# A change to a kernel

A Trainium2 kernel in raw Bass. Each change is traced through the code before it is run; then its result is given, and at the end why.

## The inputs

From the reference program:

~~~python
kernel_name = 'mk_dlrm_tower_d1_rec_r8_82cdd1'
~~~

The reference program's inputs, by name, type and shape:

~~~text
r_dense_x: float32 [2048, 128]
ids: int32 [2048, 26]
tbl_0: float32 [1250, 128]
tbl_1: float32 [1250, 128]
tbl_2: float32 [1250, 128]
tbl_3: float32 [12500, 128]
tbl_4: float32 [1250, 128]
tbl_5: float32 [12500, 128]
tbl_6: float32 [1000, 128]
tbl_7: float32 [125000, 128]
tbl_8: float32 [12500, 128]
tbl_9: float32 [12500, 128]
tbl_10: float32 [12500, 128]
tbl_11: float32 [1000, 128]
tbl_12: float32 [1000, 128]
tbl_13: float32 [1250, 128]
tbl_14: float32 [1000, 128]
tbl_15: float32 [1000, 128]
tbl_16: float32 [12500, 128]
tbl_17: float32 [1000, 128]
tbl_18: float32 [12500, 128]
tbl_19: float32 [12500, 128]
tbl_20: float32 [1250, 128]
tbl_21: float32 [1000, 128]
tbl_22: float32 [1250, 128]
tbl_23: float32 [1250, 128]
tbl_24: float32 [1000, 128]
tbl_25: float32 [1000, 128]
W_top1: float32 [479, 512]
b_top1: float32 [512]
W_top2: float32 [512, 256]
b_top2: float32 [256]
W_top3: float32 [256, 1]
~~~

## The kernel

This version passes the check below. Lines that stand in the diff are not repeated here, as marked.

~~~python
from contextlib import ExitStack
import concourse.bass as bass
import numpy as np
from concourse import mybir
B, D, F = 2048, 128, 27
SIZES = [1250, 1250, 1250, 12500, 1250, 12500, 1000, 125000, 12500, 12500, 12500, 1000, 1000,
         1250, 1000, 1000, 12500, 1000, 12500, 12500, 1250, 1000, 1250, 1250, 1000, 1000]
P = 128
NB, TL, Q, G = 8, 2, 4, 32
C = B // NB
ROWS = 125
NT = 10
RESIDENT = sorted(range(26), key=lambda f: SIZES[f])[:NT]
# ... lines 14 to 20 stand in the diff
STAGES, UNIT = 5, 8 * D
TABLE_UNITS = [(j, c, min(8, CHUNKS[j] - c)) for j in range(NT) for c in range(0, CHUNKS[j], 8)]
UNITS_UPTO = [sum(1 for u in TABLE_UNITS if u[0] <= j) for j in range(NT)]
NU = len(TABLE_UNITS)
W_UNITS = 3
IDB = 5
H1, H2 = 512, 256
PAIRS = F * (F - 1) // 2
# ... lines 29 to 34 stand in the diff
    return flat
def w1_order():
    def row(a, b):
# ... lines 38 to 45 stand in the diff
    with ExitStack() as ctx:
        def sb(name, shape, dt=fp32):
            return ctx.enter_context(nc.sbuf_tensor(name, shape, dt))
        def ps(name, shape, dt=fp32):
            return ctx.enter_context(nc.psum_tensor(name, shape, dt))
        def sem(name):
            return ctx.enter_context(nc.semaphore(name))
        ident = sb("ident", [P, P])
        ones = sb("ones", [P, 1])
        rowid = {n: sb(f"rowid{n}", [P, n]) for n in sorted(set(CHUNKS))}
        ids_all = sb("ids_all", [P, NB, TL, NG], i32)
# ... lines 57 to 63 stand in the diff
        zc = sb("zc", [P, F, TL * G])
# ... lines 65 to 111 stand in the diff
        unit_loaded = [sem(f"unit_loaded{i}") for i in range(STAGES)]
        weights_loaded = sem("weights_loaded")
        hi_ready = sem("hi_ready")
        lo_ready = sem("lo_ready")
        onehot_ready = sem("onehot_ready")
        onehot_used = sem("onehot_used")
        picked_copied = sem("picked_copied")
        rows_transposed, transposed_copied = sem("rows_transposed"), sem("transposed_copied")
        products_ready, products_copied = sem("products_ready"), sem("products_copied")
        dense_hi_ready, dense_lo_ready = sem("dense_hi_ready"), sem("dense_lo_ready")
        z_hi_ready, z_lo_ready = ([sem(f"{n}{k}") for k in range(ZC)] for n in ("z_hi_ready", "z_lo_ready"))
# ... lines 123 to 129 stand in the diff
        l3_full, y_ready = sem("l3_full"), sem("y_ready")
        y_stored = sem("y_stored")
        PAIR = NT // 2
        TU = (NG + 3) // 4
        TSIZE = [min(4, NG - 4 * u) for u in range(TU)]
        GS = 16
# ... lines 136 to 163 stand in the diff
        @block.sync
        def _(sp):
            def load_dense(b):
                sp.dma_start(dense_x[:, :], dense_t[:, bass.ds(b * C, C)]).then_inc(dense_loaded, 16)
            def load_idb(b, j):
                sp.dma_start(idb[:, j % IDB, :], col_ids[j, bass.ds(b * C, C)].partition_broadcast(P)).then_inc(idb_loaded[j % IDB], 16)
            def stage_free(i):
                if i >= STAGES:
                    sp.wait_ge(hi_ready, i - STAGES + 1)
                    sp.wait_ge(lo_ready, i - STAGES + 1)
            def load_unit(i):
                j, c, n = TABLE_UNITS[i]
                stage_free(i)
                src = tables[RESIDENT[j]].rearrange("(p c) d -> p (c d)", c=CHUNKS[j])
                for rows_ in (slice(0, 112), slice(112, ROWS)):
                    sp.dma_start(stage[rows_, i % STAGES, 0:n * D],
                                 src[rows_, c * D:(c + n) * D]).then_inc(unit_loaded[i % STAGES], 16)
            sp.dma_start(ids_all[:, 0, :, :], row_ids[:, 0]).then_inc(ids0_loaded, 16)
            load_idb(0, 0)
            load_unit(0)
            for j in range(1, IDB):
                load_idb(0, j)
                load_unit(j)
            load_dense(0)
            sp.dma_start(ids_all[:, 1:NB, :, :], row_ids[:, 1:NB]).then_inc(ids_loaded, 16)
# ... lines 189 to 209 stand in the diff
                sp.dma_start(y[bass.ds(b * C, C), :].rearrange("s o -> o s"), ys[:, :]).then_inc(y_stored, 16)
            def exchange(b):
# ... lines 212 to 217 stand in the diff
                    sp.wait_ge(products_copied, g_use(b, t, GU - 1) + 1)
                    first, n = (t * G, G) if last_block(b) else (0, TL * G)
                    for q in range(Q):
                        c = q * TL * G + first
                        sp.dma_start(scratch.rearrange("(i j) c -> i j c", j=F)[:, :, c:c + n],
                                     zc[32 * q:32 * q + F, :, first:first + n]).then_inc(scratch_written, 16)
                sp.wait_ge(scratch_written, (b + (TL if last_block(b) else 1)) * Q * 16)
                base = scratch[0:1, :].offset
                for k in range(ZC):
                    n = min(ZI, F - 1 - ZI * k)
                    src = bass.AP(scratch.tensor, base + (28 * ZI * k + 1) * C, [[28 * C, n], [C, ZD], [1, C]])
                    sp.dma_start(z[0:n * ZD, k, :], src).then_inc(z_loaded[k], 16)
                src = bass.AP(scratch.tensor, base + 14 * C, [[28 * C, ZD], [1, C]])
# ... lines 231 to 241 stand in the diff
                sp.wait_ge(dense_hi_ready, b)
                sp.wait_ge(dense_lo_ready, b)
                load_dense(b)
            early_idb(1)
            next_dense(1)
            exchange(0)
            with sp.Fori(1, NB - 1) as b:
                late_idb(b)
                early_idb(b + 1)
                next_dense(b + 1)
                exchange(b)
                store_y(b - 1)
            late_idb(NB - 1)
            exchange(NB - 1)
            store_y(NB - 2)
            store_y(NB - 1)
            sp.wait_ge(y_stored, NB * 16)
        @block.gpsimd
        def _(pool):
            def gather(b, t):
                for k, f in enumerate(GATHERED):
                    if k % 4 == 0 and b > 0:
                        pool.wait_ge(rows_transposed, (b - 1) * TL * TU + t * TU + k // 4 + 1)
                    pool.indirect_dma_start(
                        out=rows[:, t, k, :], out_offset=None, in_=tables[f],
                        in_offset=bass.IndirectOffsetOnAxis(ap=ids_all[:, b, t, k:k + 1], axis=0),
                    ).then_inc(gathered[t][k // 4], 16)
            pool.memset(ident[:, :], 0.0).then_inc(memset_done, 1)
            for n in rowid:
                pool.iota(rowid[n][:, :], pattern=[[1, n]], base=0, channel_multiplier=n,
                          allow_small_or_imprecise_dtypes=True).then_inc(consts_ready, 1)
            pool.wait_ge(memset_done, 1)
            pool.affine_select(out=ident[:, :], in_=ident[:, :], compare_op=ALU.not_equal, fill=1.0,
                               base=0, pattern=[[-1, P]], channel_multiplier=1).then_inc(consts_ready, 1)
            pool.wait_ge(ids0_loaded, 16)
            for t in range(TL):
                gather(0, t)
            pool.wait_ge(ids_loaded, 16)
            for b in range(1, NB):
                for t in range(TL):
                    gather(b, t)
        @block.tensor
        def _(pe):
            def pick_rows(b, j):
                if j == 0 and not early(b, 1):
                    pe.wait_ge(picked_copied, b * PAIR)
                if j == 0 and not early(b, 2):
                    pe.wait_ge(y_ready, b - 1)
                if j % 2 == 0 and j >= 4:
                    pe.wait_ge(picked_copied, b * PAIR + j // 2 - 1)
                if early(b, 1):
# ... lines 293 to 304 stand in the diff
                if not early(n, 2):
                    pe.wait_ge(transposed_copied, n - 1)
                for f in range(4 * u, 4 * u + TSIZE[u]):
# ... lines 308 to 376 stand in the diff
                                                start=(i == 0), stop=(i == H2 // P - 1))
                else:
                    pe.wait_ge(terms_ready, b + 1)
                    nc.tensor.matmul(l3_bank[:, 0:C], ones_r[:, :], terms_lo[:, :], start=True, stop=False)
                    last = nc.tensor.matmul(l3_bank[:, 0:C], ones_r[:, :], terms_hi[:, :], start=False, stop=True)
                last.then_inc(l3_full, 1)
            pe.wait_ge(banks_cleared, len(gram))
# ... lines 384 to 422 stand in the diff
                    last = nc.scalar.copy(out, src[:, :, :, t, :, :])
                last.then_inc(picked_copied, 1)
            def copy_transposed(b, t, u):
                act.wait_ge(rows_transposed, (b * TL + t) * TU + u + 1)
                nf = TSIZE[u]
                nc.scalar.copy(feature(t, NT + 4 * u, nf),
                               ring_t[(t * TU + u) % 2][:, 0:nf * P].rearrange("d (f s e) -> d f s e", f=nf, e=2)).then_inc(transposed_copied, 1)
            def table_hi(i):
                j, c, n = TABLE_UNITS[i]
                act.wait_ge(unit_loaded[i % STAGES], 32 * (i // STAGES + 1))
                nc.scalar.copy(tab_hi[0:ROWS, FIRST[j] + c:FIRST[j] + c + n, :].rearrange("p c d -> p (c d)"),
                               stage[0:ROWS, i % STAGES, 0:n * D]).then_inc(hi_ready, 1)
            def weight_hi(part):
                i = NU + part
# ... lines 437 to 459 stand in the diff
                for k in range(ZC):
                    act.wait_ge(z_loaded[k], (b + 1) * ZDMAS[k] * 16)
                    nc.scalar.copy(z_hi[0:ZROWS, k, :], z[0:ZROWS, k, :]).then_inc(z_hi_ready[k], 1)
            def round_dense(b):
                act.wait_ge(dense_loaded, (b + 1) * 16)
# ... lines 465 to 479 stand in the diff
                if not early(b, 1):
                    act.wait_ge(y_stored, b * 16)
                nc.scalar.copy(ys[0:1, :], l3_bank[:, 0:C]).then_inc(y_ready, 1)
            def copy_dense(b):
                act.wait_ge(dense_loaded, (b + 1) * 16)
                if not early(b, 1):
                    act.wait_ge(products_ready, b * TL * GU)
# ... lines 487 to 505 stand in the diff
                    step(0, i - 1)
            round_dense(0)
# ... lines 508 to 549 stand in the diff
                                        ALU.subtract).then_inc(dense_lo_ready, 1)
            def round_z(b, k):
                dve.wait_ge(z_loaded[k], (b + 1) * ZDMAS[k] * 16)
                nc.vector.tensor_copy(z_hi[0:ZROWS, k, :], z[0:ZROWS, k, :]).then_inc(z_hi_ready[k], 1)
            def z_rest(b, k):
# ... lines 555 to 570 stand in the diff
                dve.wait_ge(h2_scaled, b + 1)
                nc.vector.scalar_tensor_tensor(h2[:, 0, :], h2[:, 1, :], w3s[:, 1:2], h2[:, 0, :],
                                               ALU.mult, ALU.add).then_inc(h2_summed, 1)
                dve.wait_ge(h2_summed, b + 1)
                nc.vector.tensor_copy(terms_hi[:, :], h2[:, 0, :]).then_inc(terms_hi_ready, 1)
                dve.wait_ge(terms_hi_ready, b + 1)
                nc.vector.tensor_tensor(terms_lo[:, :], h2[:, 0, :], terms_hi[:, :].bitcast(fp32),
                                        ALU.subtract).then_inc(terms_ready, 1)
            def table_lo(i):
                j, c, n = TABLE_UNITS[i]
                dve.wait_ge(hi_ready, i + 1)
                hi, lo = (x[0:ROWS, FIRST[j] + c:FIRST[j] + c + n, :].rearrange("p c d -> p (c d)") for x in (tab_hi, tab_lo))
                nc.vector.tensor_tensor(lo, stage[0:ROWS, i % STAGES, 0:n * D], hi.bitcast(fp32), ALU.subtract).then_inc(lo_ready, 1)
            def weight_lo(part):
                i = NU + part
# ... lines 586 to 592 stand in the diff
                    w2_parts = (x[:, :, :].rearrange("p k n -> p (k n)") for x in (w2_lo, w2_hi))
                    last = nc.vector.tensor_tensor(next(w2_parts), stage[:, i % STAGES, :], next(w2_parts).bitcast(fp32), ALU.subtract)
                last.then_inc(lo_ready, 1)
            for bank in gram:
                nc.vector.memset(bank[:, :], 0.0).then_inc(banks_cleared, 1)
            nc.vector.memset(ones[:, :], 1.0).then_inc(ones_set, 1)
# ... lines 599 to 604 stand in the diff
                table_lo(i)
                if 1 <= i < NT:
                    compare_table(0, i)
# ... lines 608 to 642 stand in the diff
    nc = _bacc.Bacc("TRN2", target_bir_lowering=False, num_devices=1)
    arrays, args = {}, {}
    def give(name, a):
        a = np.ascontiguousarray(a)
        arrays[f"in_{name}"] = a
        args[name] = nc.dram_tensor(f"in_{name}", a.shape, mybir.dt.from_np(a.dtype), kind="ExternalInput").ap()
        return args[name]
    tables = [give(f"tbl_{f}", inputs[f"tbl_{f}"]) for f in range(26)]
    dense_t = give("r_dense_x", np.asarray(inputs["r_dense_x"]).T)
# ... lines 652 to 661 stand in the diff
~~~

## The check

Each version is built for the chip and then run in the instruction-level simulator with its race detector on. The run must end, and the outputs must be finite and agree with the reference within bounds. A version can fail by a data race, a semaphore race, a deadlock, NaN or inf, wrong values, a read of memory that it has not written, or a refusal by the build. The simulator fills memory that was never written with NaN and refuses most reads of bytes that still belong to an earlier tile.

## Change 1, to the kernel above

~~~diff
--- before.py
+++ after.py
@@ -14,7 +14,7 @@
 CHUNKS = [SIZES[f] // ROWS for f in RESIDENT]
 FIRST = [sum(CHUNKS[:j]) for j in range(NT + 1)]
 KCH = FIRST[NT]
-SLOTS = 16
+WIDE = 4
 GATHERED = [f for f in range(26) if f not in RESIDENT]
 NG = len(GATHERED)
 ORDER = RESIDENT + GATHERED + [26]
@@ -29,6 +29,7 @@
 ZI, ZD = 9, 13
 ZROWS = ZI * ZD
 ZC = PAIRS // ZROWS
+KROWS = [ZROWS] * (ZC - 1) + [ZROWS + 1, D]
 def pair_rows():
     flat = [28 * i + d for i in range(F - 1) for d in range(1, ZD + 1)]
     flat += [28 * i + 14 for i in range(PAIRS - len(flat))]
@@ -38,8 +39,8 @@
         a, b = min(a, b), max(a, b)
         return a * (F - 1) - a * (a - 1) // 2 + b - a - 1
     rows = [row(ORDER[r // F], ORDER[r % F]) for r in pair_rows()]
-    return np.array(rows + list(range(PAIRS, PAIRS + D)))
-def build(nc, dense_t, row_ids, col_ids, tables, w1, b1, w2, b2, w3, y):
+    return np.array(rows)
+def build(nc, dense_t, row_ids, col_ids, tables, w1, w2, b2, w3, y):
     fp32, f32r, i32 = mybir.dt.float32, mybir.dt.float32r, mybir.dt.int32
     ALU, ACT = mybir.AluOpType, mybir.ActivationFunctionType
     scratch = nc.dram_tensor("scratch", (F * F, C), fp32, kind="Internal").ap()
@@ -57,7 +58,7 @@
         idb = sb("idb", [P, IDB, C], i32)
         tab_hi = sb("tab_hi", [P, KCH, D], f32r)
         tab_lo = sb("tab_lo", [P, KCH, D], f32r)
-        onehot = sb("onehot", [P, SLOTS, C], f32r)
+        onehot = sb("onehot", [P, 18, C], f32r)
         rows = sb("rows", [P, TL, NG, D])
         dense_x = sb("dense_x", [P, C])
         et = sb("et", [P, TL, P // 2, F, 2])
@@ -65,47 +66,47 @@
         shared = nc.sbuf_base
         z = sb("z", [P, ZC, C])
         z_hi, z_lo = (sb(n, [P, ZC, C], f32r) for n in ("z_hi", "z_lo"))
-        h1 = sb("h1", [P, 2, C])
         h1_hi, h1_lo = (sb(n, [P, H1 // P, C], f32r) for n in ("h1_hi", "h1_lo"))
         h2 = sb("h2", [P, H2 // P, C])
+        terms_hi, terms_lo = (sb(n, [P, C], f32r) for n in ("terms_hi", "terms_lo"))
         stage = nc.alloc_sbuf_tensor_at("stage", [P, STAGES, UNIT], fp32, offset=shared)
         dense_hi, dense_lo = (sb(n, [P, C], f32r) for n in ("dense_hi", "dense_lo"))
         w1_hi, w1_lo = (sb(n, [P, ZC + 1, H1], f32r) for n in ("w1_hi", "w1_lo"))
         w2_hi, w2_lo = (sb(n, [P, H1 // P, H2], f32r) for n in ("w2_hi", "w2_lo"))
         w3s = sb("w3s", [P, H2 // P])
-        b1s = sb("b1s", [P, H1 // P])
         b2s = sb("b2s", [P, H2 // P])
-        terms_hi, terms_lo = (sb(n, [P, C], f32r) for n in ("terms_hi", "terms_lo"))
         ones_r = sb("ones_r", [P, 1], f32r)
         ys = sb("ys", [1, C])
         ring_t = [ps(f"ring_t{i}", [P, 512]) for i in range(2)]
         ring_m = [ps(f"ring_m{i}", [P, 512]) for i in range(2)]
-        gram = [ps(f"gram{i}", [P, 512]) for i in range(4)]
+        gram = [ps(f"gram{i}", [P, 512]) for i in range(2)]
+        mlp = ps("mlp", [P, 512])
+        numbers = ps("numbers", [P, sum(rowid), WIDE])
         l3_bank = ring_m[0][0:1, :]
-        def g_bank(k):
-            return gram[k]
         def last_block(b):
             return isinstance(b, int) and b == NB - 1
         L1_UNITS, L2_UNITS = H1 // P, H2 // P
-        def h1_parts(b):
-            return [[o] for o in range(L1_UNITS)] if at_end(b) else [[0, 1], [2, 3]]
-        def at_end(b):
-            return isinstance(b, int) and b >= NB - 2
         def l1_out(b, o):
-            if at_end(b):
-                banks = [g_bank(2), g_bank(3), *ring_t] if last_block(b) else [*ring_t, *ring_m]
-                return banks[o][:, 0:C]
-            return g_bank(2 + o // 2)[:, (o % 2) * C:(o % 2 + 1) * C]
+            banks = [*gram, *ring_t] if last_block(b) else [*gram, *gram]
+            return banks[o][:, 0:C]
         def l2_out(b, o):
-            if at_end(b):
-                banks = [ring_m[1], g_bank(0)] if last_block(b) else [g_bank(0), g_bank(1)]
-                return banks[o][:, 0:C]
-            return ring_m[1][:, o * C:(o + 1) * C]
+            if last_block(b):
+                return [ring_m[1], mlp][o][:, 0:C]
+            return mlp[:, o * C:(o + 1) * C]
+        def unit_slots(i):
+            j, c, n = TABLE_UNITS[i]
+            first = 16 if c else 8 * (j % 2)
+            return onehot[0:ROWS, first:first + n, :]
+        def unit_used_before(b, i):
+            if i >= 2 and i < NT:
+                return b * NU + i - 1
+            return (b - 1) * NU + (i if i >= NT else NT - 2 + i) + 1
         def feature(t, slot, n=1):
             return et[:, t, :, slot:slot + n, :].rearrange("d s f e -> d f s e")
         memset_done = sem("memset_done")
         consts_ready = sem("consts_ready")
         banks_cleared, ones_rounded = sem("banks_cleared"), sem("ones_rounded")
+        numbers_ready, bias_row_ready = sem("numbers_ready"), sem("bias_row_ready")
         ids0_loaded, ids_loaded = sem("ids0_loaded"), sem("ids_loaded")
         idb_loaded = [sem(f"idb_loaded{i}") for i in range(IDB)]
         dense_loaded, dense_copied = sem("dense_loaded"), sem("dense_copied")
@@ -123,7 +124,7 @@
         h1_hi_ready, h1_lo_ready = sem("h1_hi_ready"), sem("h1_lo_ready")
         scratch_written = sem("scratch_written")
         z_loaded = [sem(f"z_loaded{k}") for k in range(ZC)]
-        l1_full, h1_ready = sem("l1_full"), sem("h1_ready")
+        l1_full = sem("l1_full")
         ones_set, h2_summed, terms_hi_ready = sem("ones_set"), sem("h2_summed"), sem("terms_hi_ready")
         h2_scaled, terms_ready = sem("h2_scaled"), sem("terms_ready")
         l2_full, h2_ready = sem("l2_full"), sem("h2_ready")
@@ -136,28 +137,17 @@
         GU = G // GS
         ZDMAS = [1, 1, 2]
         STEPS = NT
-        L1_STEP = 7
+        L1_STEP, Z_STEP = 6, 5
+        TURNS = {1: (0, 0), 2: (0, 1), 3: (0, 2), 4: (0, 3), 5: (1, 0), 6: (1, 1), 7: (1, 2), 8: (1, 3)}
         gathered = [[sem(f"gathered{t}_{u}") for u in range(TU)] for t in range(TL)]
         def transposed(b, t):
             return (b * TL + t + 1) * TU
-        def picked_before_mlp_ends(b):
-            return NB * PAIR if isinstance(b, int) else (b + 2) * PAIR
         def g_use(b, t, u):
             return b * (TL * GU) + t * GU + u
         def early(n, depth):
             return isinstance(n, int) and n < depth
-        def mlp_inside(b):
-            return not (early(b, 1) or last_block(b))
-        def onehot_free(b, k):
-            if k >= SLOTS:
-                return b * KCH + k - SLOTS + 1
-            return (b - 1) * KCH + range(k, KCH, SLOTS)[-1] + 1
-        def turns0(j):
-            return {3: [0], 5: [1], 7: [2], 9: [3]}.get(j, [])
-        def turns1(t, u):
-            return {(0, 1): [0, 1], (1, 0): [2, 3]}.get((t, u), [])
         def products_in(t, u):
-            return g_bank(2 * t + u)[:, 0:GS * F].rearrange("p (s j) -> p j s", j=F)
+            return gram[u][:, 0:GS * F].rearrange("p (s j) -> p j s", j=F)
         def products_out(t, u):
             return zc[:, :, t * G + GS * u:t * G + GS * (u + 1)]
         block = ctx.enter_context(nc.Block())
@@ -189,21 +179,22 @@
             for i in range(IDB, NU):
                 load_unit(i)
                 if i < NT:
-                    sp.wait_ge(onehot_ready, FIRST[i - IDB + 1])
+                    sp.wait_ge(onehot_ready, UNITS_UPTO[i - IDB])
                     load_idb(0, i)
+            row = 0
             for i in (NU, NU + 1):
                 stage_free(i)
                 for k in (2 * (i - NU), 2 * (i - NU) + 1):
-                    n = ZROWS if k < ZC else D
+                    n = KROWS[k]
                     sp.dma_start(stage[0:n, i % STAGES, (k % 2) * H1:(k % 2 + 1) * H1],
-                                 w1[k * ZROWS:k * ZROWS + n]).then_inc(unit_loaded[i % STAGES], 16)
+                                 w1[row:row + n]).then_inc(unit_loaded[i % STAGES], 16)
+                    row += n
             i = NU + 2
             stage_free(i)
             for k in range(2):
                 sp.dma_start(stage[:, i % STAGES, k * 2 * H2:(k + 1) * 2 * H2].rearrange("p (k n) -> p k n", n=H2),
                              w2.rearrange("(k p) n -> p k n", p=P)[:, 2 * k:2 * k + 2, :]).then_inc(unit_loaded[i % STAGES], 16)
             sp.dma_start(w3s[:, :], w3).then_inc(weights_loaded, 16)
-            sp.dma_start(b1s[:, :], b1).then_inc(weights_loaded, 16)
             sp.dma_start(b2s[:, :], b2).then_inc(weights_loaded, 16)
             def store_y(b):
                 sp.wait_ge(y_ready, b + 1)
@@ -212,6 +203,7 @@
                 if early(b, 1):
                     sp.wait_ge(hi_ready, NU + W_UNITS)
                     sp.wait_ge(lo_ready, NU + W_UNITS)
+                    sp.wait_ge(bias_row_ready, 2)
                 else:
                     sp.wait_ge(z_lo_ready[ZC - 1], b)
                 for t in range(TL) if last_block(b) else [TL - 1]:
@@ -231,11 +223,11 @@
                 sp.dma_start(z[ZROWS - ZD:ZROWS, ZC - 1, :], src).then_inc(z_loaded[ZC - 1], 16)
             def early_idb(b):
                 for j in range(IDB):
-                    sp.wait_ge(onehot_ready, (b - 1) * KCH + FIRST[NT - IDB + j + 1])
+                    sp.wait_ge(onehot_ready, (b - 1) * NU + UNITS_UPTO[NT - IDB + j])
                     load_idb(b, j)
             def late_idb(b):
                 for j in range(IDB, NT):
-                    sp.wait_ge(onehot_ready, b * KCH + FIRST[j - IDB + 1])
+                    sp.wait_ge(onehot_ready, b * NU + UNITS_UPTO[j - IDB])
                     load_idb(b, j)
             def next_dense(b):
                 sp.wait_ge(dense_copied, b)
@@ -293,12 +285,16 @@
                     pe.wait_ge(hi_ready, UNITS_UPTO[j])
                     pe.wait_ge(lo_ready, UNITS_UPTO[j])
                 out = ring_m[(j // 2) % 2][:, (j % 2) * C:(j % 2 + 1) * C]
-                for k in range(FIRST[j], FIRST[j + 1]):
-                    pe.wait_ge(onehot_ready, b * KCH + k + 1)
-                    chosen = onehot[0:ROWS, k % SLOTS, :]
-                    nc.tensor.matmul(out, tab_hi[0:ROWS, k, :], chosen, start=(k == FIRST[j]), stop=False)
-                    nc.tensor.matmul(out, tab_lo[0:ROWS, k, :], chosen,
-                                     start=False, stop=(k == FIRST[j + 1] - 1)).then_inc(onehot_used, 1)
+                for i, (unit, c, n) in enumerate(TABLE_UNITS):
+                    if unit != j:
+                        continue
+                    pe.wait_ge(onehot_ready, b * NU + i + 1)
+                    chosen = unit_slots(i)
+                    for k in range(c, c + n):
+                        nc.tensor.matmul(out, tab_hi[0:ROWS, FIRST[j] + k, :], chosen[:, k - c, :], start=(k == 0), stop=False)
+                        last = nc.tensor.matmul(out, tab_lo[0:ROWS, FIRST[j] + k, :], chosen[:, k - c, :],
+                                                start=False, stop=(k == CHUNKS[j] - 1))
+                    last.then_inc(onehot_used, 1)
             def transpose_rows(b, t, u):
                 pe.wait_ge(gathered[t][u], (b + 1) * TSIZE[u] * 16)
                 n = (b * TL + t) * TU + u
@@ -308,69 +304,59 @@
                     last = nc.tensor.transpose(ring_t[(t * TU + u) % 2][:, (f % 4) * P:(f % 4 + 1) * P],
                                                rows[:, t, f, :], ident[:, :])
                 last.then_inc(rows_transposed, 1)
-            def products(b, t):
-                if t == 0:
-                    pe.wait_ge(transposed_copied, transposed(b, 0))
+            def products(b, t, u):
+                pe.wait_ge(transposed_copied, transposed(b, t))
+                if (t, u) == (0, 0):
                     pe.wait_ge(picked_copied, (b + 1) * PAIR)
                     pe.wait_ge(dense_copied, b + 1)
-                for u in range(GU):
-                    for v in turns1(t, u):
-                        transpose_rows(b, 1, v)
-                    if t == 1 and u == 0:
-                        pe.wait_ge(transposed_copied, transposed(b, 1))
-                    if not early(b, 1):
-                        pe.wait_ge(products_copied, g_use(b - 1, t, u) + 1)
-                    if mlp_inside(b):
-                        if (t, u) == (0, 1):
-                            layer2(b - 1)
-                        if (t, u) == (1, 0):
-                            pe.wait_ge(h1_ready, b * L1_UNITS)
-                            layer3(b - 1)
-                    for k in range(GS):
-                        for q in range(Q):
-                            s = q * G + GS * u + k
-                            one = et[:, t, s // 2, :, s % 2]
-                            last = nc.tensor.matmul(g_bank(2 * t + u)[32 * q:32 * q + F, k * F:(k + 1) * F],
-                                                    one, one[:, 0:F], start=True, stop=True)
-                    last.then_inc(products_ready, 1)
+                if t == 1:
+                    pe.wait_ge(products_copied, g_use(b, 0, u) + 1)
+                elif not early(b, 1):
+                    pe.wait_ge(products_copied, g_use(b - 1, 1, u) + 1)
+                    pe.wait_ge(h1_lo_ready, (b - 1) * L1_UNITS + 3 + u)
+                for k in range(GS):
+                    for q in range(Q):
+                        s = q * G + GS * u + k
+                        one = et[:, t, s // 2, :, s % 2]
+                        last = nc.tensor.matmul(gram[u][32 * q:32 * q + F, k * F:(k + 1) * F],
+                                                one, one[:, 0:F], start=True, stop=True)
+                last.then_inc(products_ready, 1)
             def times(out, w_hi, w_lo, x_hi, x_lo, start, stop):
                 nc.tensor.matmul(out, w_hi, x_lo, start=start, stop=False)
                 nc.tensor.matmul(out, w_lo, x_hi, start=False, stop=False)
                 return nc.tensor.matmul(out, w_hi, x_hi, start=False, stop=stop)
             def wait_for_layer1(b):
                 pe.wait_ge(lo_ready, NU + W_UNITS)
+                pe.wait_ge(bias_row_ready, 2)
                 pe.wait_ge(dense_lo_ready, b + 1)
-                if isinstance(b, int) and b == NB - 2:
-                    pe.wait_ge(transposed_copied, transposed(NB - 1, TL - 1))
-                else:
-                    pe.wait_ge(products_copied, (b + 1) * TL * GU)
+                pe.wait_ge(products_copied, (b + 1) * TL * GU)
             def layer1(b, o, i):
                 k = (i - 1) % (ZC + 1)
-                n, cols = ZROWS if k < ZC else D, slice(o * P, (o + 1) * P)
+                n, cols = KROWS[k], slice(o * P, (o + 1) * P)
                 if o == 0 and k < ZC:
                     pe.wait_ge(z_lo_ready[k], b + 1)
+                if o >= 2 and i == 0 and not last_block(b):
+                    pe.wait_ge(h1_lo_ready, b * L1_UNITS + o - 1)
                 x_hi, x_lo = (z_hi[0:n, k, :], z_lo[0:n, k, :]) if k < ZC else (dense_hi[:, :], dense_lo[:, :])
                 last = times(l1_out(b, o), w1_hi[0:n, k, cols], w1_lo[0:n, k, cols], x_hi, x_lo, i == 0, i == ZC)
                 if i == ZC:
                     last.then_inc(l1_full, 1)
             def layer2(b):
-                pe.wait_ge(picked_copied, picked_before_mlp_ends(b))
-                if at_end(b):
-                    pe.wait_ge(products_copied, NB * TL * GU)
                 terms = [(o, i) for o in range(H2 // P) for i in range(H1 // P)]
-                if at_end(b):
+                if last_block(b):
                     terms.sort(key=lambda term: term[1])
-                ends = {part[0]: part[-1] for part in h1_parts(b)}
+                elif not early(b, 1):
+                    pe.wait_ge(h2_ready, b * L2_UNITS)
                 for o, i in terms:
-                    if o == 0 and i in ends:
-                        pe.wait_ge(h1_lo_ready, b * L1_UNITS + ends[i] + 1)
+                    if o == 0:
+                        pe.wait_ge(h1_lo_ready, b * L1_UNITS + i + 1)
                     cols = slice(o * P, (o + 1) * P)
                     last = times(l2_out(b, o), w2_hi[:, i, cols], w2_lo[:, i, cols],
                                  h1_hi[:, i, :], h1_lo[:, i, :], i == 0, i == H1 // P - 1)
                     if i == H1 // P - 1:
                         last.then_inc(l2_full, 1)
             def layer3(b):
-                if isinstance(b, int):
+                if last_block(b):
                     for i in range(H2 // P):
                         pe.wait_ge(h2_ready, b * L2_UNITS + i + 1)
                         last = nc.tensor.matmul(l3_bank[:, 0:C], w3s[:, i:i + 1], h2[:, i, :],
@@ -384,39 +370,39 @@
             pe.wait_ge(ones_rounded, 1)
             pe.wait_ge(consts_ready, 1 + len(rowid))
             def one_block(b):
+                behind = not early(b, 1)
                 for j in range(STEPS):
-                    for u in turns0(j):
-                        transpose_rows(b, 0, u)
+                    if j in TURNS:
+                        transpose_rows(b, *TURNS[j])
                     pick_rows(b, j)
-                    if j in (L1_STEP, L1_STEP + 1) and mlp_inside(b):
+                    if behind and j >= L1_STEP:
                         if j == L1_STEP:
                             wait_for_layer1(b - 1)
-                        for o in (2 * (j - L1_STEP), 2 * (j - L1_STEP) + 1):
-                            for i in range(ZC + 1):
-                                layer1(b - 1, o, i)
-                for t in range(TL):
-                    products(b, t)
+                        for i in range(ZC + 1):
+                            layer1(b - 1, j - L1_STEP, i)
+                products(b, 0, 0)
+                if behind:
+                    layer2(b - 1)
+                products(b, 0, 1)
+                products(b, 1, 0)
+                if behind:
+                    layer3(b - 1)
+                products(b, 1, 1)
             one_block(0)
-            pe.wait_ge(weights_loaded, 3 * 16)
+            pe.wait_ge(weights_loaded, 2 * 16)
             with pe.Fori(1, NB - 1) as b:
                 one_block(b)
             one_block(NB - 1)
-            wait_for_layer1(NB - 2)
-            for o in range(H1 // P):
-                for i in range(ZC + 1):
-                    layer1(NB - 2, o, i)
-            layer2(NB - 2)
             wait_for_layer1(NB - 1)
             for i in range(ZC + 1):
                 for o in range(H1 // P):
                     layer1(NB - 1, o, i)
-            layer3(NB - 2)
             layer2(NB - 1)
             layer3(NB - 1)
         @block.scalar
         def _(act):
             def copy_picked(b, jj):
-                act.wait_ge(onehot_used, b * KCH + FIRST[2 * jj + 2])
+                act.wait_ge(onehot_used, b * NU + UNITS_UPTO[2 * jj + 1])
                 src = ring_m[jj % 2][:, :].rearrange("d (h q t g e) -> d h q t g e", h=2, q=Q, t=TL, e=2)
                 for t in range(TL):
                     out = et[:, t, :, 2 * jj:2 * jj + 2, :].rearrange("d (q g) f e -> d f q g e", q=Q)
@@ -437,23 +423,16 @@
                 act.wait_ge(unit_loaded[i % STAGES], 32 * (i // STAGES + 1))
                 if part < 2:
                     for c in (2 * part, 2 * part + 1):
-                        n = ZROWS if c < ZC else D
+                        n = KROWS[c]
                         last = nc.scalar.copy(w1_hi[0:n, c, :], stage[0:n, i % STAGES, (c % 2) * H1:(c % 2 + 1) * H1])
                 else:
                     last = nc.scalar.copy(w2_hi[:, :, :].rearrange("p k n -> p (k n)"), stage[:, i % STAGES, :])
                 last.then_inc(hi_ready, 1)
-            def copy_products(b, t):
-                if t == 0 and not early(b, 1):
+            def copy_products(b, t, u):
+                if (t, u) == (0, 0) and not early(b, 1):
                     act.wait_ge(scratch_written, b * Q * 16)
-                for u in range(GU):
-                    for v in turns1(t, u):
-                        copy_transposed(b, 1, v)
-                    if (t, u) == (0, 1) and mlp_inside(b):
-                        relu2(b - 1)
-                    if (t, u) == (1, 0) and mlp_inside(b):
-                        copy_y(b - 1)
-                    act.wait_ge(products_ready, g_use(b, t, u) + 1)
-                    nc.scalar.copy(products_out(t, u), products_in(t, u)).then_inc(products_copied, 1)
+                act.wait_ge(products_ready, g_use(b, t, u) + 1)
+                nc.scalar.copy(products_out(t, u), products_in(t, u)).then_inc(products_copied, 1)
             def round_z(b):
                 if not early(b, 1):
                     act.wait_ge(l1_full, b * L1_UNITS)
@@ -465,15 +444,14 @@
                 if not early(b, 1):
                     act.wait_ge(l1_full, b * L1_UNITS)
                 nc.scalar.copy(dense_hi[:, :], dense_x[:, :]).then_inc(dense_hi_ready, 1)
-            def relu1(b, part):
-                act.wait_ge(l1_full, b * L1_UNITS + part[-1] + 1)
-                if not (part[0] == 0 and early(b, 1)):
-                    act.wait_ge(h1_lo_ready, b * L1_UNITS + part[-1] + 1 - 2)
-                for o in part:
-                    nc.scalar.activation(h1[:, o % 2, :], l1_out(b, o), ACT.Relu, bias=b1s[:, o:o + 1]).then_inc(h1_ready, 1)
+            def relu1(b, o):
+                act.wait_ge(l1_full, b * L1_UNITS + o + 1)
+                if o == 0 and not early(b, 1):
+                    act.wait_ge(l2_full, b * L2_UNITS)
+                nc.scalar.activation(h1_hi[:, o, :], l1_out(b, o), ACT.Relu).then_inc(h1_hi_ready, 1)
             def relu2(b):
                 for o in range(L2_UNITS):
-                    act.wait_ge(l2_full, b * L2_UNITS + (o + 1 if at_end(b) else L2_UNITS))
+                    act.wait_ge(l2_full, b * L2_UNITS + (o + 1 if last_block(b) else L2_UNITS))
                     nc.scalar.activation(h2[:, o, :], l2_out(b, o), ACT.Relu, bias=b2s[:, o:o + 1]).then_inc(h2_ready, 1)
             def copy_y(b):
                 act.wait_ge(l3_full, b + 1)
@@ -487,19 +465,30 @@
                 nc.scalar.copy(et[:, :, :, F - 1, :].rearrange("d t (q g) e -> d q t g e", q=Q),
                                dense_x[:, :].rearrange("d (q t g e) -> d q t g e", q=Q, t=TL, e=2)).then_inc(dense_copied, 1)
             def step(b, j):
+                behind = not early(b, 1)
+                if j > L1_STEP and behind:
+                    relu1(b - 1, j - L1_STEP - 1)
                 if j == 2:
                     copy_dense(b)
-                for u in turns0(j):
-                    copy_transposed(b, 0, u)
-                if j == L1_STEP - 1 and not early(b, 1):
+                if j in TURNS:
+                    copy_transposed(b, *TURNS[j])
+                if j == Z_STEP and behind:
                     round_z(b - 1)
-                if j == L1_STEP + 1 and mlp_inside(b):
-                    relu1(b - 1, [0, 1])
-                if j == L1_STEP + 2 and mlp_inside(b):
-                    relu1(b - 1, [2, 3])
-                    round_dense(b)
                 if j % 2 == 1:
                     copy_picked(b, j // 2)
+            def finish(b):
+                behind = not early(b, 1)
+                if behind:
+                    relu1(b - 1, L1_UNITS - 1)
+                    round_dense(b)
+                copy_products(b, 0, 0)
+                if behind:
+                    relu2(b - 1)
+                copy_products(b, 0, 1)
+                copy_products(b, 1, 0)
+                if behind:
+                    copy_y(b - 1)
+                copy_products(b, 1, 1)
             for i in range(NU):
                 table_hi(i)
                 if 1 <= i <= NT - 1:
@@ -508,42 +497,37 @@
             step(0, NT - 1)
             for part in range(W_UNITS):
                 weight_hi(part)
-            for t in range(TL):
-                copy_products(0, t)
-            act.wait_ge(weights_loaded, 3 * 16)
-            def rest_of_block(b):
+            finish(0)
+            act.wait_ge(weights_loaded, 2 * 16)
+            with act.Fori(1, NB - 1) as b:
                 for j in range(STEPS):
                     step(b, j)
-                for t in range(TL):
-                    copy_products(b, t)
-            with act.Fori(1, NB - 1) as b:
-                rest_of_block(b)
-            rest_of_block(NB - 1)
-            for b in (NB - 2, NB - 1):
-                for part in h1_parts(b):
-                    relu1(b, part)
-                if b == NB - 1:
-                    copy_y(NB - 2)
-                relu2(b)
+                finish(b)
+            for j in range(STEPS):
+                step(NB - 1, j)
+            finish(NB - 1)
+            for o in range(L1_UNITS):
+                relu1(NB - 1, o)
+            relu2(NB - 1)
             copy_y(NB - 1)
         @block.vector
         def _(dve):
-            def compare(b, k):
-                j = next(j for j in range(NT) if k < FIRST[j + 1])
-                if k == FIRST[j]:
+            def compare(b, i):
+                j, c, n = TABLE_UNITS[i]
+                if c == 0:
                     dve.wait_ge(idb_loaded[j % IDB], (b * (NT // IDB) + j // IDB + 1) * 16)
-                if k >= SLOTS or not early(b, 1):
-                    dve.wait_ge(onehot_used, onehot_free(b, k))
-                c = k - FIRST[j]
-                nc.vector.tensor_scalar(onehot[0:ROWS, k % SLOTS, :], idb[0:ROWS, j % IDB, :],
-                                        rowid[CHUNKS[j]][0:ROWS, c:c + 1], None, ALU.is_equal).then_inc(onehot_ready, 1)
+                if 2 <= i < NT or not early(b, 1):
+                    dve.wait_ge(onehot_used, unit_used_before(b, i))
+                first = sum(m for m in rowid if m < CHUNKS[j]) + c
+                shape = [ROWS, n, C // WIDE, WIDE]
+                ids = idb[0:ROWS, j % IDB, :].rearrange("p (o s r) -> p o s r", o=1, r=WIDE).broadcast_to(shape)
+                row = numbers[0:ROWS, first:first + n, :].unsqueeze(2).broadcast_to(shape)
+                nc.vector.tensor_tensor(unit_slots(i).rearrange("p n (s r) -> p n s r", r=WIDE), ids, row,
+                                        ALU.is_equal).then_inc(onehot_ready, 1)
             def compare_table(b, j):
-                for k in range(FIRST[j], FIRST[j + 1]):
-                    compare(b, k)
-            def round_dense(b):
-                dve.wait_ge(dense_loaded, (b + 1) * 16)
-                dve.wait_ge(l1_full, b * L1_UNITS)
-                nc.vector.tensor_copy(dense_hi[:, :], dense_x[:, :]).then_inc(dense_hi_ready, 1)
+                for i in range(NU):
+                    if TABLE_UNITS[i][0] == j:
+                        compare(b, i)
             def dense_rest(b):
                 dve.wait_ge(dense_hi_ready, b + 1)
                 nc.vector.tensor_tensor(dense_lo[:, :], dense_x[:, :], dense_hi[:, :].bitcast(fp32),
@@ -555,16 +539,10 @@
                 dve.wait_ge(z_hi_ready[k], b + 1)
                 nc.vector.tensor_tensor(z_lo[0:ZROWS, k, :], z[0:ZROWS, k, :], z_hi[0:ZROWS, k, :].bitcast(fp32),
                                         ALU.subtract).then_inc(z_lo_ready[k], 1)
-            def split_h1(b, part):
-                dve.wait_ge(h1_ready, b * L1_UNITS + part[-1] + 1)
-                if part[0] == 0 and not early(b, 1):
-                    dve.wait_ge(l2_full, b * L2_UNITS)
-                first, n = part[0], len(part)
-                src = h1[:, first % 2:first % 2 + n, :].rearrange("p k c -> p (k c)")
-                hi, lo = (x[:, first:first + n, :].rearrange("p k c -> p (k c)") for x in (h1_hi, h1_lo))
-                nc.vector.tensor_copy(hi, src).then_inc(h1_hi_ready, n)
-                dve.wait_ge(h1_hi_ready, b * L1_UNITS + part[-1] + 1)
-                nc.vector.tensor_tensor(lo, src, hi.bitcast(fp32), ALU.subtract).then_inc(h1_lo_ready, n)
+            def h1_rest(b, o):
+                dve.wait_ge(h1_hi_ready, b * L1_UNITS + o + 1)
+                nc.vector.scalar_tensor_tensor(h1_lo[:, o, :], l1_out(b, o), 0.0, h1_hi[:, o, :].bitcast(fp32),
+                                               ALU.max, ALU.subtract).then_inc(h1_lo_ready, 1)
             def layer3_terms(b):
                 dve.wait_ge(h2_ready, (b + 1) * L2_UNITS)
                 nc.vector.tensor_scalar(h2[:, 0, :], h2[:, 0, :], w3s[:, 0:1], None, ALU.mult).then_inc(h2_scaled, 1)
@@ -586,7 +564,7 @@
                 dve.wait_ge(hi_ready, i + 1)
                 if part < 2:
                     for c in (2 * part, 2 * part + 1):
-                        n = ZROWS if c < ZC else D
+                        n = KROWS[c]
                         last = nc.vector.tensor_tensor(w1_lo[0:n, c, :], stage[0:n, i % STAGES, (c % 2) * H1:(c % 2 + 1) * H1],
                                                        w1_hi[0:n, c, :].bitcast(fp32), ALU.subtract)
                 else:
@@ -599,6 +577,11 @@
             dve.wait_ge(ones_set, 1)
             nc.vector.tensor_copy(ones_r[:, :], ones[:, :]).then_inc(ones_rounded, 1)
             dve.wait_ge(consts_ready, 1 + len(rowid))
+            for n in rowid:
+                first = sum(m for m in rowid if m < n)
+                nc.vector.tensor_copy(numbers[:, first:first + n, :],
+                                      rowid[n][:, :].unsqueeze(2).broadcast_to([P, n, WIDE])).then_inc(numbers_ready, 1)
+            dve.wait_ge(numbers_ready, len(rowid))
             for i in range(NU):
                 if i == 0:
                     compare_table(0, 0)
@@ -608,35 +591,35 @@
             dense_rest(0)
             for part in range(W_UNITS):
                 weight_lo(part)
-            for k in range(SLOTS):
-                compare(1, k)
+            nc.vector.memset(z_hi[:, ZC - 1, :].bitcast(fp32), 1.0).then_inc(bias_row_ready, 1)
+            nc.vector.memset(z_lo[:, ZC - 1, :].bitcast(fp32), 0.0).then_inc(bias_row_ready, 1)
+            compare_table(1, 0)
+            compare_table(1, 1)
             def rest_of_block(b, ahead):
                 for j in range(2, NT):
                     compare_table(b, j)
-                    if j == L1_STEP + 1:
+                    if j == L1_STEP:
                         for k in range(ZC):
                             z_rest(b - 1, k)
-                if mlp_inside(b):
-                    split_h1(b - 1, [0, 1])
-                    split_h1(b - 1, [2, 3])
-                    dense_rest(b)
-                for k in range(SLOTS) if ahead else []:
-                    compare(b + 1, k)
-                    if k == SLOTS // 2:
-                        layer3_terms(b - 1)
-            dve.wait_ge(weights_loaded, 3 * 16)
+                    if j >= L1_STEP + 2:
+                        h1_rest(b - 1, j - L1_STEP - 2)
+                if ahead:
+                    compare_table(b + 1, 0)
+                h1_rest(b - 1, 2)
+                if ahead:
+                    compare_table(b + 1, 1)
+                h1_rest(b - 1, 3)
+                dense_rest(b)
+                layer3_terms(b - 1)
+            dve.wait_ge(weights_loaded, 2 * 16)
             with dve.Fori(1, NB - 1) as b:
                 rest_of_block(b, True)
             rest_of_block(NB - 1, False)
-            for b in (NB - 2, NB - 1):
-                if b == NB - 1:
-                    round_dense(b)
-                    dense_rest(b)
-                    for k in range(ZC):
-                        round_z(b, k)
-                        z_rest(b, k)
-                for part in h1_parts(b):
-                    split_h1(b, part)
+            for k in range(ZC):
+                round_z(NB - 1, k)
+                z_rest(NB - 1, k)
+            for o in range(L1_UNITS):
+                h1_rest(NB - 1, o)
 def kernel(**inputs):
     import concourse.bacc as _bacc
     from concourse.bass_utils import run_bass_kernel_spmd as _run
@@ -652,10 +635,11 @@
     ids = np.asarray(inputs["ids"])
     row_ids = give("row_ids", ids[:, GATHERED].reshape(NB, Q, TL, G, NG).transpose(1, 3, 0, 2, 4).reshape(P, NB, TL, NG))
     col_ids = give("col_ids", ids[:, RESIDENT].T)
-    w1 = give("W_top1", np.asarray(inputs["W_top1"])[w1_order()])
+    w1, b1 = np.asarray(inputs["W_top1"]), np.asarray(inputs["b_top1"])
+    w1 = give("W_top1", np.concatenate([w1[w1_order()], b1.reshape(1, -1), w1[PAIRS:]]))
     w2 = give("W_top2", inputs["W_top2"])
-    b1, b2, w3 = (give(n, np.asarray(inputs[n]).reshape(-1, P).T) for n in ("b_top1", "b_top2", "W_top3"))
+    b2, w3 = (give(n, np.asarray(inputs[n]).reshape(-1, P).T) for n in ("b_top2", "W_top3"))
     y = nc.dram_tensor("out_y", (B, 1), mybir.dt.float32, kind="ExternalOutput").ap()
-    build(nc, dense_t, row_ids, col_ids, tables, w1, b1, w2, b2, w3, y)
+    build(nc, dense_t, row_ids, col_ids, tables, w1, w2, b2, w3, y)
     r = _run(nc, [arrays], core_ids=[0])
     return r.results[0]["out_y"]
~~~

### Trace

1. Hunks in order.
- Constants: `SLOTS` goes, `WIDE = 4` and `KROWS` arrive; `w1_order` loses its dense tail and `build` loses `b1`.
- Memory: `onehot` gets 18 slots, `h1` and `b1s` go, `terms_*` move in front of `stage`; PSUM has `gram` x2, `mlp`, `numbers`.
- Helpers: `l1_out`, `l2_out`, `unit_slots`, `unit_used_before`; semaphores `numbers_ready`, `bias_row_ready`; `h1_ready` goes. `TURNS` and `Z_STEP` set the schedule.
- SP: onehot waits count units; w1 rows are loaded by `KROWS`; `weights_loaded` totals 32.
- PE: picks by unit, `products(b, t, u)`, layer 1 at j=6..9, layers 2 and 3 between products.
- ACT: `relu1` writes `h1_hi` directly; new `finish`.
- DVE: `compare` by unit through `numbers`, `h1_rest`, two bias memsets, new tail.
- Host: bias row concatenated into w1.

2. Constants. Nine tables have 1000 rows and the tenth has 1250, so CHUNKS = nine 8s and a 10, and KCH=82. There are NU=11 units: 0..8 one per table, 9=(9,0,8), 10=(9,8,2). UNITS_UPTO = 1..9, 11. PAIRS=351, ZC=3, KROWS=[117,117,118,128].

3. Space. `onehot` grows by 2*1024 bytes and `h1` frees 2048. From `shared`, z 3072 + z_hi/z_lo 6144 + h1_hi/h1_lo 8192 + h2 2048 + terms 2048 = 21504, and `stage` needs 5*4096 = 20480, so `dense_hi` still starts after it. PSUM: 2+2+2+1 full banks, and `numbers` (18*4*4 = 288 bytes) lies in the eighth. This closes.

4. Onehot slots. Units 0..9 alternate between slots 0-7 and 8-15; unit 10 takes 16-17. Is a slot overwritten before use? Unit 2 of block b waits `b * NU + i - 1` = 11b+1, so unit 0 is used. Unit 9 waits 11b+8, so unit 7 is used. Unit 0 of block b waits 11(b-1)+9 (unit 8 used), unit 1 waits 11(b-1)+10 (unit 9), unit 10 waits 11b. PE increments once per unit, on its last matmul. `copy_picked` waits UNITS_UPTO[2jj+1]: 2, 4, 6, 8, 11. Idb reload of table j waits UNITS_UPTO[j-5], the slot's previous user. All match.

5. The compare. `ids` is int32 SBUF with n repeated at step 0; `row` is fp32 PSUM with steps 4, 0, 1 over n, 64, 4. That is three free dims, which fits the three 3-D patterns that the Trainium skill gives for this instruction. Only one input is in PSUM, as its PSUM page requires. Output is onehot in SBUF. `first` = 0 for the 8-wide tables and 8 + c for the 10-wide one, in the columns the two `numbers` copies wrote; DVE waits `numbers_ready` 2. Values p*n+c below 1250 are exact in fp32.

6. Bias row. w1 on the host is 351 pair rows, b1, then 128 dense rows: 480. Loads take 0:117, 117:234, 234:352, 352:480, so bias is at partition 117 of chunk 2. `z_hi[:, ZC - 1, :]` is set to 1.0 and z_lo to 0.0; later writes cover only 0:117. Does a memset hit live stage bytes? z_hi chunk 2 is at 5120..6144 (slot 1), z_lo chunk 2 at 8192..9216 (slot 2); units 11 and 12 sit there. ACT's reads are covered by `hi_ready` waits in `weight_lo`, and DVE's own reads precede on the same engine, where the Trainium skill has an instruction wait for the pipe to empty. SP starts loading z, and PE starts layer 1, only after `bias_row_ready` 2. The memset writes fp32 bits into an f32r tile through `bitcast(fp32)`; 1.0 and 0.0 need no rounding. Whether the build demands an f32r producer is not shown; `ones` was rounded by a copy, so a small doubt stays.

7. Gram banks. Layer 1 of b-1 uses gram[o%2]. `wait_for_layer1(b-1)` waits products_copied 4b, all of the previous block. o=2 waits h1_lo_ready 4(b-1)+1, so `h1_rest` of o=0 has read gram[0]; o=3 waits +2. Then products(b,0,u) waits 4(b-1)+3+u, that is o=2 for gram[0] and o=3 for gram[1]. products(b,1,u) waits copy of (0,u). ACT reads before h1_hi_ready and DVE after it, so no two engines meet in a bank. Rows 27..31 of quadrants are cleared at the start or hold finite layer-1 data, and SP stores only 27 rows.

8. Other banks. layer2 writes both halves of `mlp`, o=0 complete before o=1 starts, so the second start harms nothing. It waits `h2_ready` 2b, so the previous relu2 is done; relu2 waits for both halves. At the end o=0 goes to ring_m[1], after all 40 `picked_copied`, and o=1 to mlp, already read since layer3(6) waited `terms_ready` 7. layer3 uses ring_m[0] after the pick copies, and the next block's pick waits y_ready. layer1(7) uses gram and ring_t, both drained by earlier waits.

9. SBUF reuse. relu1(b,0) waits l2_full 2b before overwriting h1_hi; h1_lo follows through h1_hi_ready. relu2(b) follows copy_y(b-1), which waited l3_full, after DVE's h2 writes. round_z(b) waits l1_full 4b. In the tail DVE's round_z(7) follows h1_hi_ready 28, hence layer 1 of block 6. round_dense(b) follows relu1(b-1,3), so dense_hi is free.

10. Can the order lock, block b? PE j=6 picks, then layer1(0) needs z_lo, given by DVE after compare table 6; that needs round_z at ACT step 5 and exchange(b-1), already issued by SP. DVE compare 8 needs unit 6 used, done before layer1(0). relu1(0) is at ACT step 7, h1_rest(0) after compare 8; PE layer1(2) at j=8 waits on it, after its pick of table 8. DVE compare 9 needs unit 7, then h1_rest(1) lets layer1(3) run at j=9. compare(b+1,0) needs unit 8 and the first load of SP's early_idb(b+1), which waits for table 5 of block b. h1_rest(2) follows relu1(2) at ACT step 9, h1_rest(3) follows relu1(3) at the start of `finish`. dense_rest(b) then feeds SP's next_dense(b+1), ahead of exchange(b). layer3_terms needs relu2, issued after copy_products(0,0). No cycle.

11. Transposes. TURNS gives (0,0)..(1,3) at j=1..8, the same order in PE and ACT, and the pool's counts follow it. A ring bank waits the copy two turns back. et is rewritten only after ACT waited for all products of the previous block. Block 0 interleaves `table_hi(i)` before `step(0, i-1)`; PE pick 9 gets unit 10 from table_hi(10) before step 9.

12. Numbers. `h1_rest` computes max(l1,0) minus h1_hi, with the bias already in the product, equal to the removed split. One PSUM and one SBUF input are legal. weights_loaded is 32 for two DMAs in all three waits.

13. Weighing: no fault followed from the code. The riskiest new access is layer 1 reusing gram under products; `pe.wait_ge(h1_lo_ready, (b - 1) * L1_UNITS + 3 + u)` closes it. The remaining doubt is the bitcast memset feeding an f32r matmul, which could only end in a build refusal. The forecast is a pass.

Verdict before the run: it passes the check (chance of passing: 79 in 100).

### Result

The version failed with a data race.

~~~text
RaceCondition: Single-core race (core 0)
WRITE(z_hi) without proper synchronization with prior op READ(stage_49) which is DVE instruction #30, but this WRITE is only synchronized with DVE instructions through #28.
Prior Instruction I-3378 : DVE TensorTensor wait:S[hi_ready]>=12 out=[dt.float32r@w1_lo_set:[[2048, 117], [1, 512]]] in=[dt.float32@stage_49_set+1024:[[5120, 117], [1, 512]], dt.float32@w1_hi_set:[[2048, 117], [1, 512]]] op=AluOpType.subtract 
Current Instruction I-3385 : DVE Memset out=[dt.float32@z_hi_set+512:[[768, 128], [1, 256]]] mode=Const constant=1065353216  update:S[bias_row_ready]++1
~~~

## Trying a fix

The message sets a prior DVE read of `stage`, the TensorTensor that waits `hi_ready`>=12 (DVE #30), against the later DVE memset of `z_hi`, which is synchronized only through #28. The prior one is `weight_lo(0)` at chunk 0, reading unit 11's slot 1, elements 1024 to 1535. `z` takes 3072 bytes from `shared`, so chunk 2 of `z_hi` starts at byte 5120 and shares bytes with the tail of that read. Step 6 takes engine order as enough; a semaphore must order the pair. The added `nc.vector.memset(z_hi[:, ZC - 1, :]...)` sets the fault off. The `z_lo` memset overlays slot 2, read by `weight_lo(1)`, and has the same gap. A wait for `lo_ready` at NU + W_UNITS = 14 covers every `stage` read on DVE, and one wait serves both memsets.

~~~diff
--- before.py
+++ after.py
@@ -592,4 +592,5 @@
             for part in range(W_UNITS):
                 weight_lo(part)
+            dve.wait_ge(lo_ready, NU + W_UNITS)
             nc.vector.memset(z_hi[:, ZC - 1, :].bitcast(fp32), 1.0).then_inc(bias_row_ready, 1)
             nc.vector.memset(z_lo[:, ZC - 1, :].bitcast(fp32), 0.0).then_inc(bias_row_ready, 1)
~~~

`lo_ready` rises once per unit, 11 for tables and 3 for weights, all issued on DVE before the wait, so 14 is reached without any later work and adds no deadlock. The last increment follows the unmarked first halves of `weight_lo`; `exchange(0)` already relies on the same count. ACT's reads of `stage` are behind `hi_ready` 14. Later writes to `z_hi` and `z_lo` follow `bias_row_ready` 2. The remaining risk is a fault in the new schedule that this race hid. Chance of passing: 86 in 100.

The patched version passed the check.

The pass confirms that the wait orders both memsets behind the `stage` reads on DVE, and that no other fault that the check finds lay behind the race; the patched version was not run on a chip. The patch cures the fault and keeps the whole change. A count of 13 would do, since the memsets share no byte with unit 13's slot 3; waiting for 14 only adds that last subtraction.

## Why change 1 failed

The deciding rule comes from the message: issue order on DVE does not order a later write after an earlier read for the checker, and a semaphore wait does.

Chip (not run): probably only the checker objects. Four other subtractions lie in between; the Trainium skill (VectorE) measured that one intervening op removes a same-engine stale read, though for read after write.

In the passing kernel, SP's `lo_ready` wait in `exchange` preceded the `z` and `z_hi` writes.

The trace in hindsight. Step 6 went wrong. It found the right bytes and slots, then closed the DVE half with "DVE's own reads precede on the same engine, where the Trainium skill has an instruction wait for the pipe to empty". That takes the DRAIN as an ordering. The same page says that a next op that is not held starts earlier, that the DRAIN is not a data-visibility fence, and that AWS's compiler treats a same-engine read after write as needing a semaphore.

The printed code showed the contrast: DVE waits on its own increments elsewhere, as in `dve.wait_ge(ones_set, 1)` and `dve.wait_ge(numbers_ready, len(rowid))`, yet nothing on DVE waited on `lo_ready` before the memset. SP's wait on `bias_row_ready` orders only what comes after the memset.

Step 13 ranked gram reuse as the riskiest access and a build refusal of the bitcast as the remaining doubt. The build accepted the memset, and the patched version passed with the gram reuse in place.

To carry over. When a new write lands on bytes that earlier instructions read, here through a buffer that aliases a staging area, look for a semaphore wait, direct or through other engines, that covers those reads even when they sit on the same engine; program order on DVE does not satisfy this race detector.
